# A change to a kernel

A Trainium2 kernel in raw Bass. Each change is traced through the code before it is run; then its result is given, and at the end why.

## The inputs

From the reference program:

~~~python
kernel_name = 'mk_xattn_ffn_d1_seqx_r8_0bf208'
~~~

The reference program's inputs, by name, type and shape:

~~~text
x: float32 [64, 64, 128]
ctx_1024: float32 [64, 64, 128]
L0_xattn_w_q: float32 [128, 128]
L0_xattn_b_q: float32 [128]
L0_xattn_w_k: float32 [128, 128]
L0_xattn_b_k: float32 [128]
L0_xattn_w_v: float32 [128, 128]
L0_xattn_b_v: float32 [128]
L0_xattn_w_o: float32 [128, 128]
L0_xattn_b_o: float32 [128]
L0_ffn_k0: bool [256, 512]
L0_ffn_k1: bool [512, 512]
L0_ffn_k2: bool [512, 128]
L0_ffn_s0: float32 []
L0_ffn_s1: float32 []
L0_ffn_s2: float32 []
~~~

## The kernel

This version passes the check below.

~~~python
from contextlib import ExitStack
import concourse.bass as bass
from concourse import mybir
F32 = mybir.dt.float32
F32R = mybir.dt.float32r
U8 = mybir.dt.uint8
U32 = mybir.dt.uint32
ALU = mybir.AluOpType
ACT = mybir.ActivationFunctionType
AX = mybir.AxisListType
P = 128
SEQ = 64
HEADS = 16
DH = P // HEADS
HP = HEADS // 2
G = 4
NB = 4
CH = NB * SEQ
TILES = CH // P
UNITS = 2 * TILES
UH = HEADS // 2
SLOTS = UNITS
FF = 512
FM = FF // P
FT = 2 * FM // 2
VC = DH + 1
OC = 2 * 2 * VC
EPS = 1e-5
SCALE = float(DH) ** -0.5
LAG = 4
MISC = [
    ("front_t", 0, 1), ("out_t1", 3, 0), ("qk", 0, 1), ("pv0", 2, 0), ("wo", 3, 1), ("out_t0", 2, 0),
    ("y_t", 4, 0), ("xn2_t", 3, 1), ("pv1", 2, 0), ("v", 0, 1), ("y", 4, 0),
]
LOADS = [(0, 1, None), (1, 3, None), (3, 8, 1), (8, 16, 2)]
def program(nc, x, ctx_in, w_q, b_q, w_k, b_k, w_v, b_v, w_o, b_o, k0, k1, k2, s0, s1, s2, out):
    chunks = x.shape[0] * x.shape[1] // CH
    turns = chunks + LAG
    x_v = x.rearrange("b s d -> (b s) d").rearrange("(t p) d -> p t d", p=P)
    ctx_v = ctx_in.rearrange("b s d -> (b s) d").rearrange("(t p) d -> p t d", p=P)
    out_v = out.rearrange("b s d -> (b s) d").rearrange("(t p) d -> p t d", p=P)
    q_scr = nc.dram_tensor("q_scr", [2, G, 2, 2, DH * G, CH], F32, kind="Internal").ap()
    k_scr = nc.dram_tensor("k_scr", [2, G, 2, DH * G, CH], F32, kind="Internal").ap()
    def live(c):
        return 0 <= c < chunks
    def misc_lag_bank(name):
        return next((lag, b) for n, lag, b in MISC if n == name)
    def misc_used(name, c):
        lag, bank_no = misc_lag_bank(name)
        turn, place = c + lag, [n for n, _, _ in MISC].index(name)
        return sum(live(t - l) for t in range(turn + 1) for m, (_, l, b) in enumerate(MISC)
                   if b == bank_no and (t < turn or m < place))
    def wait(eng, sem, value):
        if value > 0:
            eng.wait_ge(sem, value)
    with ExitStack() as stack:
        def sb(name, shape, dt=F32):
            return stack.enter_context(nc.sbuf_tensor(name, shape, dt))
        def bank(name):
            return stack.enter_context(nc.psum_tensor(name, [P, 512], F32))
        def sem(name):
            return stack.enter_context(nc.semaphore(name))
        x_all = sb("x_all", [P, chunks * TILES, P])
        ctx_all = sb("ctx_all", [P, chunks * TILES, P])
        xn = sb("xn", [P, TILES, P])
        front = sb("front", [P, 2, CH])
        parts = sb("parts", [P, 2, 2, CH], F32R)
        q_st = [sb(f"q_st{n}", [P, G, NB, 2 * SEQ], F32R) for n in range(2)]
        k_st = [sb(f"k_st{n}", [P, G, 4, CH], F32R) for n in range(2)]
        v_bd = [sb(f"v_bd{n}", [P, NB, HP, 2 * VC]) for n in range(2)]
        row_max = [sb(f"row_max{n}", [P, UH]) for n in range(2)]
        shifted = [sb(f"shifted{n}", [P, UH * SEQ]) for n in range(2)]
        probs = [sb(f"probs{n}", [P, UH // 2, P]) for n in range(UNITS)]
        inv_den = [sb(f"inv_den{n}", [P, HP, 2]) for n in range(TILES)]
        attn = [sb(f"attn{n}", [P, HP, 2, DH]) for n in range(TILES)]
        attn_t = sb("attn_t", [P, CH])
        xn2 = sb("xn2", [P, TILES, P])
        xn2_t = sb("xn2_t", [P, 2, CH], F32R)
        h1 = sb("h1", [P, 2, FM, CH], F32R)
        h2 = sb("h2", [P, 2, FM, CH], F32R)
        y_t = sb("y_t", [P, CH])
        st1, st2 = (sb(f"st{n}", [P, TILES, 6]) for n in (1, 2))
        mv1, mv2 = (sb(f"mv{n}", [P, TILES, 2]) for n in (1, 2))
        ve1, ve2 = (sb(f"ve{n}", [P, TILES]) for n in (1, 2))
        rs1, rs2 = (sb(f"rs{n}", [P, TILES]) for n in (1, 2))
        w_nat = sb("w_nat", [P, 4, P])
        wq_t, wk_t, wv_t, wo_t = (sb(f"{n}_t", [P, P]) for n in ("wq", "wk", "wv", "wo"))
        bq_c, bk_c, bv_c = (sb(f"b{n}_c", [P, 1]) for n in "qkv")
        bo_row = sb("bo_row", [P, P])
        bv_rep = sb("bv_rep", [P, P])
        k0_sb = sb("k0_sb", [P, 2, FF], U8)
        k1_sb = sb("k1_sb", [P, FM, FF], U8)
        k2_sb = sb("k2_sb", [P, FM, P], U8)
        k0_diff = sb("k0_diff", [P, FF])
        w0 = sb("w0", [P, FF], F32R)
        w1 = sb("w1", [P, FM, FF], F32R)
        w2 = sb("w2", [P, FM, P], F32R)
        s_raw = sb("s_raw", [P, 3])
        s_pos, s_neg, s_sgn, s_sgn2, s_nsgn, s_abs = (
            sb(f"s_{n}", [P, 3]) for n in ("pos", "neg", "sgn", "sgn2", "nsgn", "abs"))
        s_01, s_01x4, s_fin = (sb(f"s_{n}", [P, 1]) for n in ("01", "01x4", "fin"))
        ident = sb("ident", [P, P])
        ones = sb("ones", [P, P])
        minus_half = sb("minus_half", [P, TILES])
        score_ps = [bank(f"score_ps{n}") for n in range(2)]
        turned_ps = [bank(f"turned_ps{n}") for n in range(2)]
        ffn_ps = [bank(f"ffn_ps{n}") for n in range(2)]
        misc_ps = [bank(f"misc_ps{n}") for n in range(2)]
        in_w = sem("in_w")
        in_b = sem("in_b")
        in_k = sem("in_k")
        in_s = sem("in_s")
        ones_made = sem("ones_made")
        ident_made = sem("ident_made")
        half_made = sem("half_made")
        k_zeroed = sem("k_zeroed")
        q_zeroed = sem("q_zeroed")
        v_zeroed = sem("v_zeroed")
        v_ones = sem("v_ones")
        scale_step = sem("scale_step")
        w_turned = sem("w_turned")
        w_kept = sem("w_kept")
        bv_made = sem("bv_made")
        bo_made = sem("bo_made")
        bo_kept = sem("bo_kept")
        ffn_w_made = sem("ffn_w_made")
        x_in = [sem(f"x_in{n}") for n in range(len(LOADS))]
        ctx_loaded = [sem(f"ctx_loaded{n}") for n in range(len(LOADS))]
        out_done = sem("out_done")
        q_written, k_written = sem("q_written"), sem("k_written")
        stacks_in = [sem(f"stacks_in{n}") for n in range(2)]
        st1_done, mv1_done, ve1_done, rs1_done, xn_done = (
            sem(n) for n in ("st1_done", "mv1_done", "ve1_done", "rs1_done", "xn_done"))
        x_biased = sem("x_biased")
        front_turned, qk_made, qk_hi, v_made = (
            sem(n) for n in ("front_turned", "qk_made", "qk_hi", "v_made"))
        scores_made, max_made, shift_done, scores_turned, exp_done = (
            sem(n) for n in ("scores_made", "max_made", "shift_done", "scores_turned", "exp_done"))
        pv_made, den_done, attn_turned, wo_made = (
            sem(n) for n in ("pv_made", "den_done", "attn_turned", "wo_made"))
        st2_done, mv2_done, ve2_done, rs2_done, xn2_done = (
            sem(n) for n in ("st2_done", "mv2_done", "ve2_done", "rs2_done", "xn2_done"))
        xn2_turned, xn2_hi = sem("xn2_turned"), sem("xn2_hi")
        ffn_made, ffn_hi, ffn_lo = sem("ffn_made"), sem("ffn_hi"), sem("ffn_lo")
        yt_made, y_made = sem("yt_made"), sem("y_made")
        misc_free = [sem(f"misc_free{n}") for n in range(2)]
        block = stack.enter_context(nc.Block())
        def tile(c, t, n=1):
            return slice(c * TILES + t, c * TILES + t + n)
        def misc_of(name):
            return misc_ps[misc_lag_bank(name)[1]]
        def free_misc(name):
            return misc_free[misc_lag_bank(name)[1]]
        def kept(eng, name, c):
            eng.wait_ge(free_misc(name), misc_used(name, c) + 1)
        def wait_load(eng, sems, c):
            for n, (first, _, _) in enumerate(LOADS):
                if first == c:
                    eng.wait_ge(sems[n], 16)
        @block.sync
        def _(sp):
            def load(n):
                first, end, _ = LOADS[n]
                rows = slice(first * TILES, end * TILES)
                sp.dma_start(x_all[:, rows, :], x_v[:, rows, :]).then_inc(x_in[n], 16)
                sp.dma_start(ctx_all[:, rows, :], ctx_v[:, rows, :]).then_inc(ctx_loaded[n], 16)
            load(0)
            for n, w in enumerate((w_q, w_k, w_v, w_o)):
                sp.dma_start(w_nat[:, n, :], w).then_inc(in_w, 16)
            for col, b in ((bq_c, b_q), (bk_c, b_k)):
                sp.dma_start(col[:], b.rearrange("(g h d e) -> h d g e", g=G, h=4, e=1),
                             allow_slow_non_contiguous=True).then_inc(in_b, 16)
            load(1)
            sp.dma_start(bv_c[:], b_v.rearrange("(p e) -> p e", e=1)).then_inc(in_b, 16)
            sp.dma_start(bo_row[:], b_o.partition_broadcast(P)).then_inc(in_b, 16)
            def load_ffn_weights():
                sp.dma_start(k0_sb[:], k0.rearrange("(c p) n -> p c n", p=P)).then_inc(in_k, 16)
                sp.dma_start(k1_sb[:], k1.rearrange("(c p) n -> p c n", p=P)).then_inc(in_k, 16)
                sp.dma_start(k2_sb[:], k2.rearrange("(c p) n -> p c n", p=P)).then_inc(in_k, 16)
                for n, s in enumerate((s0, s1, s2)):
                    sp.dma_start(s_raw[:, n:n + 1], s.partition_broadcast(P)).then_inc(in_s, 16)
            load_ffn_weights()
            def write_parts(c, n):
                for v in range(2):
                    for u in range(2):
                        sp.dma_start(q_scr[n, :, v, u], parts[:, 0, v, :].bitcast(F32)).then_inc(q_written, 16)
                for u in range(2):
                    sp.dma_start(k_scr[n, :, u], parts[:, 1, u, :].bitcast(F32)).then_inc(k_written, 16)
            def load_stacks(c, n):
                sp.dma_start(q_st[n][:].bitcast(F32).rearrange("p g b q -> p (g b) q")[:, :, 0:SEQ],
                             q_scr[n].rearrange("h v u (d g) (b q) -> (h v u d) (g b) q", g=G, b=NB)).then_inc(stacks_in[n], 16)
                for h4 in range(4):
                    src = k_scr[n, h4].rearrange("u (d g) t -> (u d) g t", g=G).unsqueeze(0).broadcast_to([2, 2 * DH, G, CH])
                    sp.dma_start(k_st[n][32 * h4:32 * h4 + 32, :, h4, :].bitcast(F32), src).then_inc(stacks_in[n], 16)
            for i in range(turns):
                if live(i):
                    n = i % 2
                    kept(sp, "qk", i)
                    wait(sp, stacks_in[n], 80 * (i // 2))
                    write_parts(i, n)
                    if i < 2:
                        sp.wait_ge(q_zeroed, i + 1)
                        sp.wait_ge(k_zeroed, i + 1)
                    wait(sp, scores_made, UNITS * (i - 1))
                    sp.wait_ge(q_written, 64 * (i + 1))
                    sp.wait_ge(k_written, 32 * (i + 1))
                    load_stacks(i, n)
                for n, (_, _, turn) in enumerate(LOADS):
                    if turn == i:
                        load(n)
                if live(i - 4):
                    c = i - 4
                    kept(sp, "y", c)
                    sp.dma_start(out_v[:, tile(c, 0, TILES), :], x_all[:, tile(c, 0, TILES), :]).then_inc(out_done, 16)
            sp.wait_ge(out_done, 16 * chunks)
        @block.tensor
        def _(pe):
            def misc(name, c):
                wait(pe, free_misc(name), misc_used(name, c))
                return misc_of(name)
            def turn(o, col, src, n=TILES):
                for t in range(n):
                    mm = pe.transpose(o[:, col + t * P:col + (t + 1) * P], src[:, t, :], ident[:])
                return mm
            def scores(c, u):
                p, e = divmod(u, 2)
                n = c % 2
                if u == 0:
                    pe.wait_ge(stacks_in[n], 80 * (c // 2 + 1))
                wait(pe, shift_done, UNITS * c + u - 1)
                for j in range(2):
                    g = 2 * e + j
                    q = q_st[n][:].rearrange("p g b q -> p (g b q)")
                    for b in range(2):
                        first = (g * NB + 2 * p) * 2 * SEQ + b * SEQ
                        mm = pe.matmul(score_ps[u % 2][:, j * 4 * SEQ:(j + 1) * 4 * SEQ].rearrange("p (h k) -> p h k", h=4),
                                       q[:, first:first + 2 * SEQ], k_st[n][:, g, :, (2 * p + b) * SEQ:(2 * p + b + 1) * SEQ],
                                       start=(b == 0), stop=(b == 1))
                mm.then_inc(scores_made, 1)
            def turn_scores(c, u):
                pe.wait_ge(shift_done, UNITS * c + u + 1)
                wait(pe, exp_done, UNITS * c + u - 1)
                turn(turned_ps[u % 2], 0, shifted[u % 2][:].rearrange("p (a k) -> p a k", k=P), UH // 2).then_inc(scores_turned, 1)
            def values(c, p):
                pe.wait_ge(exp_done, UNITS * c + 2 * p + 2)
                if p == 0:
                    kept(pe, "v", c)
                o = misc(f"pv{p}", c)
                for hp in range(HP):
                    mm = pe.matmul(o[:, hp * OC:(hp + 1) * OC].rearrange("p (b c) -> p b c", b=2),
                                   probs[2 * p + hp // 4][:, hp % 4, :], v_bd[c % 2][:, 2 * p:2 * p + 2, hp, :], start=True, stop=True)
                mm.then_inc(pv_made, 1)
            def turn_attn(c, p):
                kept(pe, f"pv{p}", c)
                o = misc(f"out_t{p}", c)
                pe.transpose(o[:, 0:P], attn[p][:].rearrange("p a b d -> p (a b d)"), ident[:]).then_inc(attn_turned, 1)
            def project_out(c):
                kept(pe, "out_t0", c)
                kept(pe, "out_t1", c)
                o = misc("wo", c)
                for t in range(TILES):
                    mm = pe.matmul(o[:, t * P:(t + 1) * P], attn_t[:, t * P:(t + 1) * P], wo_t[:], start=True, stop=True)
                mm.then_inc(wo_made, 1)
            def turn_front(c):
                pe.wait_ge(xn_done, c + 1)
                wait_load(pe, ctx_loaded, c)
                o = misc("front_t", c)
                turn(o, 0, xn)
                turn(o, CH, ctx_all[:, tile(c, 0, TILES), :]).then_inc(front_turned, 1)
            def project_qk(c):
                kept(pe, "front_t", c)
                if c == 0:
                    pe.wait_ge(w_kept, 4)
                o = misc("qk", c)
                pe.matmul(o[:, 0:CH], wq_t[:], front[:, 0, :], start=True, stop=True)
                pe.matmul(o[:, CH:2 * CH], wk_t[:], front[:, 1, :], start=True, stop=True).then_inc(qk_made, 1)
            def project_v(c):
                o = misc("v", c)
                w = wv_t[:].rearrange("m (a b d) -> m b a d", b=2, d=DH)
                for n in range(NB):
                    keys = front[:, 1, n * SEQ:(n + 1) * SEQ]
                    for r in range(2):
                        mm = pe.matmul(o[r * SEQ:(r + 1) * SEQ, n * SEQ:(n + 1) * SEQ].rearrange("p (a d) -> p a d", d=DH),
                                       keys, w[:, r], start=True, stop=True)
                mm.then_inc(v_made, 1)
            def layer0(c, f):
                if f == 0:
                    kept(pe, "xn2_t", c)
                    if c == 0:
                        pe.wait_ge(ffn_w_made, 1)
                        pe.wait_ge(bo_kept, 1)
                wait(pe, ffn_lo, FT * c + f - 1)
                for j in range(2):
                    m = 2 * f + j
                    for part in range(2):
                        mm = pe.matmul(ffn_ps[f % 2][:, j * CH:(j + 1) * CH], w0[:, m * P:(m + 1) * P], xn2_t[:, part, :],
                                       start=(part == 0), stop=(part == 1))
                mm.then_inc(ffn_made, 1)
            def layer1(c, f):
                wait(pe, ffn_lo, FT * c + f - 1)
                for j in range(2):
                    m = 2 * (f - 2) + j
                    for k in range(FM):
                        if f == 2 and j == 0 and k == 2:
                            pe.wait_ge(ffn_lo, FT * c + 2)
                        for part in range(2):
                            mm = pe.matmul(ffn_ps[f % 2][:, j * CH:(j + 1) * CH], w1[:, k, m * P:(m + 1) * P], h1[:, part, k, :],
                                           start=(k == 0 and part == 0), stop=(k == FM - 1 and part == 1))
                mm.then_inc(ffn_made, 1)
            def layer2(c):
                pe.wait_ge(ffn_lo, FT * (c + 1))
                o = misc("y_t", c)
                for k in range(FM):
                    for part in range(2):
                        mm = pe.matmul(o[:, 0:CH], w2[:, k, :], h2[:, part, k, :],
                                       start=(k == 0 and part == 0), stop=(k == FM - 1 and part == 1))
                mm.then_inc(yt_made, 1)
            pe.wait_ge(ident_made, 1)
            pe.wait_ge(in_w, 64)
            turn(ffn_ps[0], 0, w_nat, 4).then_inc(w_turned, 1)
            for i in range(turns):
                if live(i - 2):
                    scores(i - 2, 2)
                    turn_scores(i - 2, 1)
                if live(i):
                    turn_front(i)
                if live(i - 3):
                    turn_attn(i - 3, 1)
                if live(i - 4):
                    layer1(i - 4, 2)
                if live(i):
                    project_qk(i)
                if live(i - 2):
                    scores(i - 2, 3)
                    turn_scores(i - 2, 2)
                    values(i - 2, 0)
                if live(i - 3):
                    project_out(i - 3)
                if live(i - 4):
                    layer1(i - 4, 3)
                if live(i - 1):
                    scores(i - 1, 0)
                if live(i - 2):
                    turn_scores(i - 2, 3)
                    turn_attn(i - 2, 0)
                if i == 0:
                    pe.wait_ge(bv_made, 1)
                    pe.matmul(ffn_ps[1][:, 0:P], bv_rep[:], wo_t[:], start=True, stop=True).then_inc(bo_made, 1)
                if live(i - 4):
                    layer2(i - 4)
                if live(i - 3):
                    pe.wait_ge(xn2_done, i - 2)
                    turn(misc("xn2_t", i - 3), 0, xn2).then_inc(xn2_turned, 1)
                if live(i - 1):
                    scores(i - 1, 1)
                    turn_scores(i - 1, 0)
                if live(i - 2):
                    values(i - 2, 1)
                if live(i):
                    project_v(i)
                if live(i - 4):
                    kept(pe, "y_t", i - 4)
                    turn(misc("y", i - 4), 0, y_t[:].rearrange("p (t d) -> p t d", d=P)).then_inc(y_made, 1)
                if live(i - 3):
                    layer0(i - 3, 0)
                    layer0(i - 3, 1)
        @block.scalar
        def _(act):
            def hi_ffn(c, f):
                h = h1 if f < 2 else h2
                act.wait_ge(ffn_made, FT * c + f + 1)
                m = 2 * (f % 2)
                act.activation(h[:, 0, m:m + 2, :], ffn_ps[f % 2][:].rearrange("p (m t) -> p m t", m=2), ACT.Relu).then_inc(ffn_hi, 1)
            def exp(c, u):
                act.wait_ge(scores_turned, UNITS * c + u + 1)
                wait(act, pv_made, TILES * (c - 1) + u // 2 + 1)
                act.activation(probs[u][:].rearrange("p a q -> p (a q)"), turned_ps[u % 2][:], ACT.Exp, scale=SCALE).then_inc(exp_done, 1)
            def keep_v(c):
                act.wait_ge(v_made, c + 1)
                wait(act, pv_made, TILES * (c - 1))
                if c == 0:
                    act.wait_ge(v_ones, 1)
                src = misc_of("v")[:, 0:NB * SEQ].rearrange("p (b a d) -> p b a d", b=NB, d=DH)
                for r in range(2):
                    rows = slice(r * SEQ, (r + 1) * SEQ)
                    cp = act.copy(v_bd[c % 2][rows, :, :, r * VC:r * VC + DH], src[rows])
                cp.then_inc(free_misc("v"), 1)
            def keep_attn_t(c, p):
                act.wait_ge(attn_turned, TILES * c + p + 1)
                if p == 0:
                    wait(act, wo_made, c)
                act.copy(attn_t[:, p * P:(p + 1) * P], misc_of(f"out_t{p}")[:, 0:P]).then_inc(free_misc(f"out_t{p}"), 1)
            def keep_front(c):
                act.wait_ge(front_turned, c + 1)
                wait(act, v_made, c)
                act.copy(front[:].rearrange("p a t -> p (a t)"), misc_of("front_t")[:]).then_inc(free_misc("front_t"), 1)
            def hi_qk(c):
                act.wait_ge(qk_made, c + 1)
                wait(act, q_written, 64 * c)
                wait(act, k_written, 32 * c)
                for n, bias in enumerate((bq_c, bk_c)):
                    op = act.activation(parts[:, n, 0, :], misc_of("qk")[:, n * CH:(n + 1) * CH], ACT.Identity, bias=bias[:, 0:1])
                op.then_inc(qk_hi, 1)
            act.wait_ge(w_turned, 1)
            for n, w in enumerate((wq_t, wk_t)):
                act.copy(w[:].rearrange("p (h d g) -> p g h d", h=4, g=G),
                         ffn_ps[0][:, n * P:(n + 1) * P].rearrange("p (g h d) -> p g h d", g=G, h=4)).then_inc(w_kept, 1)
            for n, w in enumerate((wv_t, wo_t)):
                act.copy(w[:], ffn_ps[0][:, (n + 2) * P:(n + 3) * P]).then_inc(w_kept, 1)
            act.wait_ge(in_b, 64)
            for i in range(turns):
                if live(i - 2):
                    exp(i - 2, 1)
                if live(i):
                    keep_front(i)
                if live(i - 3):
                    keep_attn_t(i - 3, 1)
                if live(i - 4):
                    hi_ffn(i - 4, 2)
                if live(i):
                    hi_qk(i)
                if live(i - 2):
                    exp(i - 2, 2)
                if live(i - 4):
                    hi_ffn(i - 4, 3)
                if live(i - 2):
                    exp(i - 2, 3)
                    keep_attn_t(i - 2, 0)
                if live(i - 4):
                    act.wait_ge(yt_made, i - 3)
                    act.copy(y_t[:], misc_of("y_t")[:, 0:CH]).then_inc(free_misc("y_t"), 1)
                if live(i - 3):
                    act.wait_ge(xn2_turned, i - 2)
                    act.copy(xn2_t[:, 0, :], misc_of("xn2_t")[:, 0:CH]).then_inc(xn2_hi, 1)
                if live(i - 1):
                    exp(i - 1, 0)
                if live(i):
                    keep_v(i)
                if live(i - 3):
                    hi_ffn(i - 3, 0)
                    hi_ffn(i - 3, 1)
        @block.gpsimd
        def _(pool):
            pool.memset(ones[:], 1.0).then_inc(ones_made, 1)
            pool.wait_ge(ones_made, 1)
            pool.affine_select(out=ident[:], in_=ones[:], compare_op=ALU.is_equal, fill=0.0, base=0,
                               pattern=[[-1, P]], channel_multiplier=1).then_inc(ident_made, 1)
            pool.memset(minus_half[:], -0.5).then_inc(half_made, 1)
            pool.wait_ge(half_made, 1)
            def rstd(c, ve, rs, ve_done, rs_done):
                pool.wait_ge(ve_done, c + 1)
                pool.tensor_tensor(rs[:], ve[:], minus_half[:], ALU.pow).then_inc(rs_done, 1)
            rstd(0, ve1, rs1, ve1_done, rs1_done)
            for n in range(2):
                pool.memset(k_st[n][:].bitcast(U32), 0).then_inc(k_zeroed, 1)
            for i in range(turns):
                if live(i + 1):
                    rstd(i + 1, ve1, rs1, ve1_done, rs1_done)
                if live(i):
                    if i == 0:
                        pool.wait_ge(bo_kept, 1)
                    pool.wait_ge(xn_done, i + 1)
                    xa = x_all[:, tile(i, 0, TILES), :]
                    pool.tensor_tensor(xa, xa, bo_row[:].unsqueeze(1).broadcast_to([P, TILES, P]), ALU.add).then_inc(x_biased, 1)
                if live(i - 3):
                    rstd(i - 3, ve2, rs2, ve2_done, rs2_done)
        @block.vector
        def _(dve):
            def stats(c, st, mv, ve, st_done, mv_done, ve_done):
                for t in range(TILES):
                    op = dve.bn_stats(st[:, t, :], x_all[:, c * TILES + t, :])
                op.then_inc(st_done, 1)
                dve.wait_ge(st_done, c + 1)
                for t in range(TILES):
                    op = dve.bn_aggr(mv[:, t, :], st[:, t, :])
                op.then_inc(mv_done, 1)
                dve.wait_ge(mv_done, c + 1)
                dve.tensor_scalar(ve[:], mv[:, :, 1], EPS, None, ALU.add).then_inc(ve_done, 1)
            def normalise(c, dst, mv, rs, rs_done, done, free):
                dve.wait_ge(rs_done, c + 1)
                wait(dve, free, c)
                for t in range(TILES):
                    op = dve.tensor_scalar(dst[:, t, :], x_all[:, c * TILES + t, :], mv[:, t, 0:1], rs[:, t:t + 1], ALU.subtract, ALU.mult)
                op.then_inc(done, 1)
            def stats1(c):
                wait_load(dve, x_in, c)
                stats(c, st1, mv1, ve1, st1_done, mv1_done, ve1_done)
            def normalise1(c):
                normalise(c, xn, mv1, rs1, rs1_done, xn_done, front_turned)
            def shift(c, u):
                n = u % 2
                scores = score_ps[n][:].rearrange("p (a k) -> p a k", a=UH)
                dve.wait_ge(scores_made, UNITS * c + u + 1)
                dve.tensor_reduce(row_max[n][:], scores, AX.X, ALU.max).then_inc(max_made, 1)
                dve.wait_ge(max_made, UNITS * c + u + 1)
                wait(dve, scores_turned, UNITS * c + u - 1)
                dve.tensor_tensor(shifted[n][:].rearrange("p (a k) -> p a k", a=UH), scores,
                                  row_max[n][:].unsqueeze(2).broadcast_to([P, UH, SEQ]), ALU.subtract).then_inc(shift_done, 1)
            def lo_ffn(c, f):
                h = h1 if f < 2 else h2
                m = 2 * (f % 2)
                dve.wait_ge(ffn_hi, FT * c + f + 1)
                dve.scalar_tensor_tensor(out=h[:, 1, m:m + 2, :], in0=ffn_ps[f % 2][:].rearrange("p (m t) -> p m t", m=2), scalar=0.0,
                                         in1=h[:, 0, m:m + 2, :].bitcast(F32), op0=ALU.max, op1=ALU.subtract).then_inc(ffn_lo, 1)
            def lo_part(lo, hi, product, bias):
                return dve.scalar_tensor_tensor(out=lo, in0=product, scalar=bias, in1=hi.bitcast(F32), op0=ALU.add, op1=ALU.subtract)
            def normalise_attn(c, p):
                dve.wait_ge(pv_made, TILES * c + p + 1)
                wait(dve, attn_turned, TILES * (c - 1) + p + 1)
                o = misc_of(f"pv{p}")[:, 0:HP * OC].rearrange("p (a b r c) -> p b a r c", a=HP, b=2, r=2)
                for b in range(2):
                    rows = slice(b * SEQ, (b + 1) * SEQ)
                    op = dve.reciprocal(inv_den[p][rows], o[rows, b, :, :, DH])
                op.then_inc(den_done, 1)
                dve.wait_ge(den_done, TILES * c + p + 1)
                for b in range(2):
                    rows = slice(b * SEQ, (b + 1) * SEQ)
                    op = dve.tensor_tensor(attn[p][rows], o[rows, b, :, :, 0:DH],
                                           inv_den[p][rows].unsqueeze(3).broadcast_to([SEQ, HP, 2, DH]), ALU.mult)
                op.then_inc(free_misc(f"pv{p}"), 1)
            def add_attention(c):
                dve.wait_ge(wo_made, c + 1)
                dve.wait_ge(x_biased, c + 1)
                xa = x_all[:, tile(c, 0, TILES), :]
                dve.tensor_tensor(xa, misc_of("wo")[:, 0:CH].rearrange("p (t d) -> p t d", t=TILES), xa, ALU.add).then_inc(free_misc("wo"), 1)
                kept(dve, "wo", c)
                stats(c, st2, mv2, ve2, st2_done, mv2_done, ve2_done)
            def lo_qk(c):
                dve.wait_ge(qk_hi, c + 1)
                for n, bias in enumerate((bq_c, bk_c)):
                    op = lo_part(parts[:, n, 1, :], parts[:, n, 0, :], misc_of("qk")[:, n * CH:(n + 1) * CH], bias[:, 0:1])
                op.then_inc(free_misc("qk"), 1)
            stats1(0)
            normalise1(0)
            for n in range(2):
                dve.memset(q_st[n][:].bitcast(U32), 0).then_inc(q_zeroed, 1)
            for n in range(2):
                dve.memset(v_bd[n][:], 0.0).then_inc(v_zeroed, 1)
            dve.wait_ge(v_zeroed, 2)
            for n in range(2):
                for r in range(2):
                    op = dve.memset(v_bd[n][r * SEQ:(r + 1) * SEQ, :, :, r * VC + DH:r * VC + DH + 1], 1.0)
            op.then_inc(v_ones, 1)
            dve.wait_ge(in_b, 64)
            dve.wait_ge(ones_made, 1)
            dve.tensor_scalar(bv_rep[:], ones[:], bv_c[:, 0:1], None, ALU.mult).then_inc(bv_made, 1)
            def setup_ffn():
                dve.wait_ge(in_s, 48)
                dve.wait_ge(in_k, 48)
                dve.tensor_scalar(s_pos[:], s_raw[:], 0.0, None, ALU.is_gt)
                dve.tensor_scalar(s_neg[:], s_raw[:], 0.0, None, ALU.is_lt).then_inc(scale_step, 1)
                dve.wait_ge(scale_step, 1)
                dve.tensor_tensor(s_sgn[:], s_pos[:], s_neg[:], ALU.subtract)
                dve.tensor_tensor(k0_diff[:], k0_sb[:, 0, :], k0_sb[:, 1, :], ALU.subtract).then_inc(scale_step, 1)
                dve.wait_ge(scale_step, 2)
                dve.tensor_scalar(s_sgn2[:], s_sgn[:], 2.0, None, ALU.mult)
                dve.tensor_scalar(s_nsgn[:], s_sgn[:], -1.0, None, ALU.mult)
                dve.tensor_tensor(s_abs[:], s_raw[:], s_sgn[:], ALU.mult).then_inc(scale_step, 1)
                dve.wait_ge(scale_step, 3)
                dve.tensor_scalar(w0[:], k0_diff[:], s_sgn2[:, 0:1], None, ALU.mult)
                dve.tensor_scalar(w1[:], k1_sb[:], s_sgn2[:, 1:2], s_nsgn[:, 1:2], ALU.mult, ALU.add)
                dve.tensor_scalar(w2[:], k2_sb[:], 2.0, -1.0, ALU.mult, ALU.add)
                dve.tensor_tensor(s_01[:], s_abs[:, 0:1], s_abs[:, 1:2], ALU.mult).then_inc(scale_step, 1)
                dve.wait_ge(scale_step, 4)
                dve.tensor_scalar(s_01x4[:], s_01[:], 4.0, None, ALU.mult).then_inc(scale_step, 1)
                dve.wait_ge(scale_step, 5)
                dve.tensor_tensor(s_fin[:], s_01x4[:], s_raw[:, 2:3], ALU.mult).then_inc(ffn_w_made, 1)
                dve.wait_ge(ffn_w_made, 1)
            for i in range(turns):
                if live(i - 2):
                    shift(i - 2, 2)
                if live(i):
                    lo_qk(i)
                if live(i - 4):
                    lo_ffn(i - 4, 2)
                if live(i + 1):
                    stats1(i + 1)
                if live(i - 2):
                    shift(i - 2, 3)
                    normalise_attn(i - 2, 0)
                if live(i - 3):
                    add_attention(i - 3)
                if live(i + 1):
                    normalise1(i + 1)
                if live(i - 4):
                    lo_ffn(i - 4, 3)
                if live(i - 3):
                    normalise(i - 3, xn2, mv2, rs2, rs2_done, xn2_done, xn2_turned)
                if live(i - 1):
                    shift(i - 1, 0)
                if i == 0:
                    dve.wait_ge(bo_made, 1)
                    dve.tensor_tensor(bo_row[:], ffn_ps[1][:, 0:P], bo_row[:], ALU.add).then_inc(bo_kept, 1)
                    setup_ffn()
                if live(i - 3):
                    dve.wait_ge(xn2_hi, i - 2)
                    lo_part(xn2_t[:, 1, :], xn2_t[:, 0, :], misc_of("xn2_t")[:, 0:CH], 0.0).then_inc(free_misc("xn2_t"), 1)
                if live(i - 1):
                    shift(i - 1, 1)
                if live(i - 2):
                    normalise_attn(i - 2, 1)
                if live(i - 4):
                    dve.wait_ge(y_made, i - 3)
                    xa = x_all[:, tile(i - 4, 0, TILES), :]
                    dve.scalar_tensor_tensor(out=xa, in0=misc_of("y")[:, 0:CH].rearrange("p (t d) -> p t d", t=TILES), scalar=s_fin[:, 0:1], in1=xa,
                                             op0=ALU.mult, op1=ALU.add).then_inc(free_misc("y"), 1)
                if live(i - 3):
                    lo_ffn(i - 3, 0)
                    lo_ffn(i - 3, 1)
    return nc
_INS = ['x', 'ctx_1024', 'L0_xattn_w_q', 'L0_xattn_b_q', 'L0_xattn_w_k', 'L0_xattn_b_k', 'L0_xattn_w_v', 'L0_xattn_b_v',
        'L0_xattn_w_o', 'L0_xattn_b_o', 'L0_ffn_k0', 'L0_ffn_k1', 'L0_ffn_k2', 'L0_ffn_s0', 'L0_ffn_s1', 'L0_ffn_s2']
def kernel(**inputs):
    import numpy as _np
    import concourse.bacc as _bacc
    from concourse import mybir as _mybir
    from concourse.bass_utils import run_bass_kernel_spmd as _run
    nc = _bacc.Bacc("TRN2", target_bir_lowering=False, num_devices=1)
    arrays, args = {}, []
    for name in _INS:
        a = _np.ascontiguousarray(inputs[name])
        if a.ndim == 0:
            a = a.reshape(1)
        arrays[f"in_{name}_dram"] = a
        args.append(nc.dram_tensor(f"in_{name}_dram", a.shape, _mybir.dt.from_np(a.dtype), kind="ExternalInput").ap())
    shape = tuple(_np.shape(inputs['x']))
    args.append(nc.dram_tensor("out_0_dram", shape, _mybir.dt.float32, kind="ExternalOutput").ap())
    program(nc, *args)
    r = _run(nc, [arrays], core_ids=[0])
    return r.results[0]["out_0_dram"]
~~~

## The check

Each version is built for the chip and then run in the instruction-level simulator with its race detector on. The run must end, and the outputs must be finite and agree with the reference within bounds. A version can fail by a data race, a semaphore race, a deadlock, NaN or inf, wrong values, a read of memory that it has not written, or a refusal by the build. The simulator fills memory that was never written with NaN and refuses most reads of bytes that still belong to an earlier tile.

## Change 1, to the kernel above

~~~diff
--- before.py
+++ after.py
@@ -29,8 +29,8 @@
 SCALE = float(DH) ** -0.5
 LAG = 4
 MISC = [
-    ("front_t", 0, 1), ("out_t1", 3, 0), ("qk", 0, 1), ("pv0", 2, 0), ("wo", 3, 1), ("out_t0", 2, 0),
-    ("y_t", 4, 0), ("xn2_t", 3, 1), ("pv1", 2, 0), ("v", 0, 1), ("y", 4, 0),
+    ("front_t", 0, 1), ("out_t1", 3, 0), ("wo", 3, 0), ("qk", 0, 1), ("pv0", 2, 0), ("out_t0", 2, 0),
+    ("xn2_t", 3, 1), ("y_t", 4, 0), ("y", 4, 1), ("pv1", 2, 0), ("v", 0, 1),
 ]
 LOADS = [(0, 1, None), (1, 3, None), (3, 8, 1), (8, 16, 2)]
 def program(nc, x, ctx_in, w_q, b_q, w_k, b_k, w_v, b_v, w_o, b_o, k0, k1, k2, s0, s1, s2, out):
@@ -157,6 +157,12 @@
             for n, (first, _, _) in enumerate(LOADS):
                 if first == c:
                     eng.wait_ge(sems[n], 16)
+        def normalise(eng, c, dst, mv, rs, rs_done, done, free):
+            eng.wait_ge(rs_done, c + 1)
+            wait(eng, free, c)
+            for t in range(TILES):
+                op = eng.tensor_scalar(dst[:, t, :], x_all[:, c * TILES + t, :], mv[:, t, 0:1], rs[:, t:t + 1], ALU.subtract, ALU.mult)
+            op.then_inc(done, 1)
         @block.sync
         def _(sp):
             def load(n):
@@ -170,7 +176,6 @@
             for col, b in ((bq_c, b_q), (bk_c, b_k)):
                 sp.dma_start(col[:], b.rearrange("(g h d e) -> h d g e", g=G, h=4, e=1),
                              allow_slow_non_contiguous=True).then_inc(in_b, 16)
-            load(1)
             sp.dma_start(bv_c[:], b_v.rearrange("(p e) -> p e", e=1)).then_inc(in_b, 16)
             sp.dma_start(bo_row[:], b_o.partition_broadcast(P)).then_inc(in_b, 16)
             def load_ffn_weights():
@@ -179,6 +184,7 @@
                 sp.dma_start(k2_sb[:], k2.rearrange("(c p) n -> p c n", p=P)).then_inc(in_k, 16)
                 for n, s in enumerate((s0, s1, s2)):
                     sp.dma_start(s_raw[:, n:n + 1], s.partition_broadcast(P)).then_inc(in_s, 16)
+            load(1)
             load_ffn_weights()
             def write_parts(c, n):
                 for v in range(2):
@@ -328,14 +334,14 @@
                     turn_attn(i - 3, 1)
                 if live(i - 4):
                     layer1(i - 4, 2)
+                if live(i - 3):
+                    project_out(i - 3)
                 if live(i):
                     project_qk(i)
                 if live(i - 2):
                     scores(i - 2, 3)
                     turn_scores(i - 2, 2)
                     values(i - 2, 0)
-                if live(i - 3):
-                    project_out(i - 3)
                 if live(i - 4):
                     layer1(i - 4, 3)
                 if live(i - 1):
@@ -346,21 +352,21 @@
                 if i == 0:
                     pe.wait_ge(bv_made, 1)
                     pe.matmul(ffn_ps[1][:, 0:P], bv_rep[:], wo_t[:], start=True, stop=True).then_inc(bo_made, 1)
-                if live(i - 4):
-                    layer2(i - 4)
                 if live(i - 3):
                     pe.wait_ge(xn2_done, i - 2)
                     turn(misc("xn2_t", i - 3), 0, xn2).then_inc(xn2_turned, 1)
+                if live(i - 4):
+                    layer2(i - 4)
                 if live(i - 1):
                     scores(i - 1, 1)
                     turn_scores(i - 1, 0)
-                if live(i - 2):
-                    values(i - 2, 1)
-                if live(i):
-                    project_v(i)
                 if live(i - 4):
                     kept(pe, "y_t", i - 4)
                     turn(misc("y", i - 4), 0, y_t[:].rearrange("p (t d) -> p t d", d=P)).then_inc(y_made, 1)
+                if live(i - 2):
+                    values(i - 2, 1)
+                if live(i):
+                    project_v(i)
                 if live(i - 3):
                     layer0(i - 3, 0)
                     layer0(i - 3, 1)
@@ -398,6 +404,8 @@
                 act.wait_ge(qk_made, c + 1)
                 wait(act, q_written, 64 * c)
                 wait(act, k_written, 32 * c)
+                if c == 0:
+                    act.wait_ge(in_b, 64)
                 for n, bias in enumerate((bq_c, bk_c)):
                     op = act.activation(parts[:, n, 0, :], misc_of("qk")[:, n * CH:(n + 1) * CH], ACT.Identity, bias=bias[:, 0:1])
                 op.then_inc(qk_hi, 1)
@@ -407,7 +415,6 @@
                          ffn_ps[0][:, n * P:(n + 1) * P].rearrange("p (g h d) -> p g h d", g=G, h=4)).then_inc(w_kept, 1)
             for n, w in enumerate((wv_t, wo_t)):
                 act.copy(w[:], ffn_ps[0][:, (n + 2) * P:(n + 3) * P]).then_inc(w_kept, 1)
-            act.wait_ge(in_b, 64)
             for i in range(turns):
                 if live(i - 2):
                     exp(i - 2, 1)
@@ -426,12 +433,12 @@
                 if live(i - 2):
                     exp(i - 2, 3)
                     keep_attn_t(i - 2, 0)
+                if live(i - 3):
+                    act.wait_ge(xn2_turned, i - 2)
+                    act.copy(xn2_t[:, 0, :], misc_of("xn2_t")[:, 0:CH]).then_inc(xn2_hi, 1)
                 if live(i - 4):
                     act.wait_ge(yt_made, i - 3)
                     act.copy(y_t[:], misc_of("y_t")[:, 0:CH]).then_inc(free_misc("y_t"), 1)
-                if live(i - 3):
-                    act.wait_ge(xn2_turned, i - 2)
-                    act.copy(xn2_t[:, 0, :], misc_of("xn2_t")[:, 0:CH]).then_inc(xn2_hi, 1)
                 if live(i - 1):
                     exp(i - 1, 0)
                 if live(i):
@@ -456,14 +463,16 @@
             for i in range(turns):
                 if live(i + 1):
                     rstd(i + 1, ve1, rs1, ve1_done, rs1_done)
+                if live(i - 3):
+                    rstd(i - 3, ve2, rs2, ve2_done, rs2_done)
+                if live(i + 1):
+                    normalise(pool, i + 1, xn, mv1, rs1, rs1_done, xn_done, front_turned)
                 if live(i):
                     if i == 0:
                         pool.wait_ge(bo_kept, 1)
                     pool.wait_ge(xn_done, i + 1)
                     xa = x_all[:, tile(i, 0, TILES), :]
                     pool.tensor_tensor(xa, xa, bo_row[:].unsqueeze(1).broadcast_to([P, TILES, P]), ALU.add).then_inc(x_biased, 1)
-                if live(i - 3):
-                    rstd(i - 3, ve2, rs2, ve2_done, rs2_done)
         @block.vector
         def _(dve):
             def stats(c, st, mv, ve, st_done, mv_done, ve_done):
@@ -476,17 +485,9 @@
                 op.then_inc(mv_done, 1)
                 dve.wait_ge(mv_done, c + 1)
                 dve.tensor_scalar(ve[:], mv[:, :, 1], EPS, None, ALU.add).then_inc(ve_done, 1)
-            def normalise(c, dst, mv, rs, rs_done, done, free):
-                dve.wait_ge(rs_done, c + 1)
-                wait(dve, free, c)
-                for t in range(TILES):
-                    op = dve.tensor_scalar(dst[:, t, :], x_all[:, c * TILES + t, :], mv[:, t, 0:1], rs[:, t:t + 1], ALU.subtract, ALU.mult)
-                op.then_inc(done, 1)
             def stats1(c):
                 wait_load(dve, x_in, c)
                 stats(c, st1, mv1, ve1, st1_done, mv1_done, ve1_done)
-            def normalise1(c):
-                normalise(c, xn, mv1, rs1, rs1_done, xn_done, front_turned)
             def shift(c, u):
                 n = u % 2
                 scores = score_ps[n][:].rearrange("p (a k) -> p a k", a=UH)
@@ -531,7 +532,7 @@
                     op = lo_part(parts[:, n, 1, :], parts[:, n, 0, :], misc_of("qk")[:, n * CH:(n + 1) * CH], bias[:, 0:1])
                 op.then_inc(free_misc("qk"), 1)
             stats1(0)
-            normalise1(0)
+            normalise(dve, 0, xn, mv1, rs1, rs1_done, xn_done, front_turned)
             for n in range(2):
                 dve.memset(q_st[n][:].bitcast(U32), 0).then_inc(q_zeroed, 1)
             for n in range(2):
@@ -569,23 +570,22 @@
             for i in range(turns):
                 if live(i - 2):
                     shift(i - 2, 2)
-                if live(i):
-                    lo_qk(i)
-                if live(i - 4):
-                    lo_ffn(i - 4, 2)
                 if live(i + 1):
                     stats1(i + 1)
+                if live(i - 3):
+                    add_attention(i - 3)
+                if live(i - 4):
+                    lo_ffn(i - 4, 2)
+                if live(i):
+                    lo_qk(i)
                 if live(i - 2):
                     shift(i - 2, 3)
+                if live(i - 3):
+                    normalise(dve, i - 3, xn2, mv2, rs2, rs2_done, xn2_done, xn2_turned)
+                if live(i - 2):
                     normalise_attn(i - 2, 0)
-                if live(i - 3):
-                    add_attention(i - 3)
-                if live(i + 1):
-                    normalise1(i + 1)
                 if live(i - 4):
                     lo_ffn(i - 4, 3)
-                if live(i - 3):
-                    normalise(i - 3, xn2, mv2, rs2, rs2_done, xn2_done, xn2_turned)
                 if live(i - 1):
                     shift(i - 1, 0)
                 if i == 0:
@@ -597,13 +597,13 @@
                     lo_part(xn2_t[:, 1, :], xn2_t[:, 0, :], misc_of("xn2_t")[:, 0:CH], 0.0).then_inc(free_misc("xn2_t"), 1)
                 if live(i - 1):
                     shift(i - 1, 1)
-                if live(i - 2):
-                    normalise_attn(i - 2, 1)
                 if live(i - 4):
                     dve.wait_ge(y_made, i - 3)
                     xa = x_all[:, tile(i - 4, 0, TILES), :]
                     dve.scalar_tensor_tensor(out=xa, in0=misc_of("y")[:, 0:CH].rearrange("p (t d) -> p t d", t=TILES), scalar=s_fin[:, 0:1], in1=xa,
                                              op0=ALU.mult, op1=ALU.add).then_inc(free_misc("y"), 1)
+                if live(i - 2):
+                    normalise_attn(i - 2, 1)
                 if live(i - 3):
                     lo_ffn(i - 3, 0)
                     lo_ffn(i - 3, 1)
~~~

### Trace

1. The hunks in order.
- `MISC`: bank 0 becomes out_t1, wo, pv0, out_t0, y_t, pv1; bank 1 becomes front_t, qk, xn2_t, y, v.
- `normalise` moves to block level and takes the engine as an argument.
- `load(1)` is issued after the `bv_c` and `bo_row` loads.
- PE: `project_out` moves before `project_qk`; the `xn2_t` transposes move before `layer2`; `y` moves before `values(…,1)`.
- ACT: the `in_b` wait moves into `hi_qk(0)`; the xn2_t copy moves before the y_t copy.
- Pool: rstd of ve2 moves up; `normalise(pool, i + 1, xn, mv1, rs1, …)` is new.
- DVE: `normalise1(i + 1)` leaves the loop; `stats1`, `add_attention`, `lo_qk`, the xn2 normalise and `normalise_attn(…,1)` are reordered.

2. Does the new `MISC` order match PE issue order in each bank? In a full turn, PE calls `misc` on bank 0 as out_t1, wo, pv0, out_t0, y_t, pv1, and on bank 1 as front_t, qk, xn2_t, y, v. Both match the list. `misc_used` therefore still counts all earlier uses, and each use waits for all earlier frees before PE writes. ACT and DVE share the `misc_free` semaphores, but each increment follows the wait for the preceding one. No bank conflict or semaphore race arises here.

3. Can the moved `project_out` block? It needs both halves of `attn_t`. In turn i, ACT reaches `keep_attn_t(i-3,1)` after `exp(i-2,1)` and `keep_front(i)`, whose PE producers come earlier in the turn. `wo` is freed by `add_attention(i-3)`, which on DVE follows only `shift(i-2,2)` and `stats1(i+1)`. `values(i-2,0)`, which next needs bank 0, comes later on PE. This closes by `wait(pe, free_misc(name), misc_used(name, c))` always having a reachable free.

4. Later orders. `xn2_t` needs `xn2_done`, which DVE signals before `normalise_attn(i-2,0)`. PE reaches it after `turn_attn(i-2,0)`, which waits for that same DVE step; both proceed. `layer2` needs `lo_ffn(i-4,3)`, which follows on DVE. `y` needs xn2_t freed by `lo_part`, which follows `shift(i-1,0)`, whose scores were already issued. `v` needs y freed, which DVE does before `normalise_attn(i-2,1)`. No cycle is found.

5. The ACT bias wait. `bq_c` and `bk_c` are first read on ACT in `hi_qk(0)`, now behind `act.wait_ge(in_b, 64)`. Four loads of 16 give 64. DVE keeps its own wait. This closes.

6. Pool's waits in turn i. `rstd(i-3)` waits for `ve2_done` from `add_attention(i-3)`, which needs `x_biased >= i-2`, given in Pool turn i-3. `normalise(pool, i+1)` needs `front_turned >= i+1`, from `turn_front(i)`, whose `xn_done >= i+1` came in Pool turn i-1, or from DVE for chunk 0. There is no cycle. The new operands are fp32 SBUF tiles with [P,1] scalars and no PSUM, so Pool's memory restriction is respected.

7. `xn_done` now has increments from two engines. DVE makes the first; Pool's chunk-1 increment waits `front_turned >= 1`, which comes after PE's `xn_done >= 1`. The increments are ordered, and so are the writes to `xn`.

8. What did the removed `normalise1` waits hold? `dve.wait_ge(rs_done, c + 1)` made DVE wait until Pool had read `ve1`. Running normalise on DVE also kept the reads of `mv1` in the same queue as the next `bn_aggr` writes, ahead of their `st_done` wait. `mv1` and `ve1` are single tiles, not pairs, so a chunk's statistics overwrite those of the chunk before.

9. By hand, turn 0. DVE runs `stats1(1)`, writing mv1 and ve1, and raises `ve1_done` to 2. Pool then runs `rstd(1)`, reading ve1 and writing rs1, and then `normalise(pool, 1, …)`, reading `mv[:, t, 0:1]`, which signals `xn_done` = 2.
 DVE continues with `lo_qk(0)`, the `bo_made` wait, `bo_kept` and `setup_ffn`. None of these waits on `rs1_done`, on `xn_done` or on any other result of that Pool work. `qk_hi(0)` derives from chunk 0's xn only.

10. Turn 1 on DVE: `shift` is not live at chunk -1, so `stats1(2)` is first. Does `wait_load(dve, x_in, 2)` order it? `LOADS` starts are 0, 1, 3 and 8, so chunk 2 has no wait. Inside `stats`, only `st_done >= 3` and `mv_done >= 3` are waited for, both DVE's own. Thus `dve.bn_aggr(mv[:, t, :], st[:, t, :])` writes mv1 for chunk 2 with nothing ordering it after Pool's chunk-1 read of mv1. The `ve[:]` write likewise has no order against `rstd(1)`'s read of ve1.

11. Could an indirect chain supply it? Pool's chunk-1 normalise is seen by PE in `turn_front(1)`, which feeds `keep_front(1)`, `qk(1)` and then `lo_qk(1)`. On DVE `lo_qk(1)` comes after `stats1(2)`. `x_biased` is first awaited by DVE at turn 3, in `add_attention(0)`. So there is no chain. The Trainium skill's overview says engines run in parallel and order themselves only through semaphores.

12. A middle turn, i = 6: `stats1(7)` against Pool's normalise of chunk 6 in its turn 5. DVE has waited for `rs2_done >= 3` in turn 5, and Pool's `rstd(2, ve2…)` precedes normalise(6) in Pool's queue. That orders ve1, since `rstd(6)` comes earlier still, but not mv1. `shift(4,2)` depends on PE work before `turn_front(6)`. The mv1 hazard recurs at each later chunk; the last is `stats1(15)` in turn 14.

13. Remaining: `rs1` is now written by Pool, and for later chunks read by Pool, with `rs_done` waits. Pool's in-place bias on x follows `xn_done >= i+1`. For chunk 0, `ve1_done >= 2` comes after DVE's normalise in DVE's strict FIFO, as the Trainium skill's PSUM page describes the queue. The bias on x and chunk 0 close.

14. Weighing: no deadlock or bad bank order appears. The fault found is DVE overwriting `mv1` (and at first `ve1`) while Pool may still read it, first at `stats1(2)`. It is unordered on every schedule, so a race detector should meet it before any comparison of values; stale or mixed statistics would be the secondary effect. The forecast is a data race.

Verdict before the run: it fails with a data race (chance of passing: 4 in 100).

### Result

The version failed with a data race.

~~~text
RaceCondition: Single-core race (core 0)
WRITE(mv1) without proper synchronization with prior op READ(mv1) which is Pool instruction #13, but this WRITE is only synchronized with Pool instructions through #9.
Prior Instruction I-3602 :  PL TensorScalarPtr wait:S[front_turned]>=1 out=[dt.float32@xn_set:[[256, 128], [1, 128]]] in=[dt.float32@x_all_set+256:[[4096, 128], [1, 128]], dt.float32@mv1_set:[[4, 128], [1, 1]], dt.float32@rs1_set:[[2, 128], [1, 1]]] op0=AluOpType.subtract reverse0=False op1=AluOpType.mult reverse1=False apply_transpose=False is_tensor_scalar_addr=False is_scalar_tensor_tensor=False is_tensor_tensor_scan=False negate_second_output=False 
Current Instruction I-3815 : DVE BNStatsAggregate wait:S[st1_done]>=3 out=[dt.float32@mv1_set:[[4, 128], [1, 2]]] in=[dt.float32@st1_set:[[12, 128], [1, 6]]] 
~~~

## Trying a fix

Step 10 found this: the message's `st1_done>=3` write is `stats1(2)`'s `bn_aggr`; Pool instruction #13, reading `mv1` at `x_all_set+256`, is chunk 1's first normalise, beyond the synchronized #9. A repair can make DVE await that normalise before reusing `mv1` and `ve1`; `stats1` covers every chunk.

~~~diff
--- before.py
+++ after.py
@@ -488,4 +488,5 @@
             def stats1(c):
                 wait_load(dve, x_in, c)
+                wait(dve, xn_done, c)
                 stats(c, st1, mv1, ve1, st1_done, mv1_done, ve1_done)
             def shift(c, u):
~~~

Waiting for `xn_done >= c` covers Pool's `mv1` reads and the earlier `ve1` read of chunk c-1; `ve1_done` then also orders the `rs1` rewrite. The new risk is deadlock: in turn i DVE needs Pool's normalise(i) from turn i-1, whose `front_turned >= i` comes from PE turn i-1 and needs only earlier DVE work. Counts match, so passing is likely; a masked second race is the remaining risk. Chance of passing: 88 in 100.

The patched version passed the check.

The pass confirms the added wait and that it deadlocks nowhere here; the patched version was not run on a chip. It cures the fault: every rewrite of `mv1` and `ve1` now follows Pool's reads. It gives up overlap, since `bn_stats`, which writes only `st1`, is held too. A wait just before `bn_aggr` would order the same tiles; that placement was not tested.

## Why change 1 failed

The rule is in the Trainium skill's architecture page: engines run in parallel and are ordered only by semaphores, so a tile's writer has to wait for a reader on another engine. Before the change, the reads of `mv1` stood in DVE's own queue ahead of the `bn_stats` whose `st1_done` the next write waits for, and the `rs_done` wait covered Pool's read of `ve1`. A chip could mix two chunks' means (not run).

The trace in hindsight. Steps 8 to 10 decided it: the removed waits, then a rewrite of the single tile behind DVE's own counts alone. Step 11's search for an indirect chain is borne out at chunk 2.

Step 13 says "`rs1` is now written by Pool", but `rstd` ran on Pool before the change too; what moved is the read of `rs1` for later chunks. The slip does not touch the verdict.

The later recurrences in step 12 and the hazard on `ve1` are not shown by the failing run, which stopped at the first pair, though the code supports both. The patched version closes them as well, and its pass agrees with the bank orders and waits closed in steps 2 to 6.

To carry over. When a read of a reused tile moves from the engine that rewrites the tile to another engine, check that the writer waits, directly or through a chain of other waits, for the new reader's completion before it next writes those bytes. List every order that the removed block's queue position and waits used to give.
